# A change to a kernel

A Trainium2 kernel in Tile for eight cores. Each change is traced through the code before it is run; then its result is given, and at the end why.

## The inputs

From the reference program:

~~~python
kernel_name = 'mk_flamingo_gated_d1_seqx_r4_3d1d4a'
~~~

The reference program's inputs, by name, type and shape, before any split over the cores:

~~~text
x: bfloat16 [8, 512, 256]
ctx_1024: bfloat16 [8, 512, 256]
g_xattn: bfloat16 [1]
g_ffn: bfloat16 [1]
L0_xattn_w_q: bfloat16 [256, 256]
L0_xattn_b_q: bfloat16 [256]
L0_xattn_w_k: bfloat16 [256, 256]
L0_xattn_b_k: bfloat16 [256]
L0_xattn_w_v: bfloat16 [256, 256]
L0_xattn_b_v: bfloat16 [256]
L0_xattn_w_o: bfloat16 [256, 256]
L0_xattn_b_o: bfloat16 [256]
L0_ffn_gate_w: bfloat16 [8, 256]
L0_ffn_expert_w: bfloat16 [8, 256, 256]
~~~

## The kernel

This version passes the check below. Lines that stand in the diff are not repeated here, as marked.

~~~python
import numpy as np
import ml_dtypes
import concourse.bass as bass
import concourse.tile as tile
from concourse import mybir
from concourse.libnrt import (
    PhysicalAddress,
    get_dma_mask_from_physical,
    logical_to_physical_core_id,
)
BF = mybir.dt.bfloat16
F32 = mybir.dt.float32
ALU = mybir.AluOpType
ACT = mybir.ActivationFunctionType
# ... lines 15 to 27 stand in the diff
        for half in range(2):
            k = 32 * half + r % 32
# ... lines 30 to 288 stand in the diff
~~~

## The check

Each version is built for the chip and then run in the instruction-level simulator with its race detector on. The run must end, and the outputs must be finite and agree with the reference within bounds. A version can fail by a data race, a semaphore race, a deadlock, NaN or inf, wrong values, a read of memory that it has not written, or a refusal by the build. The simulator fills memory that was never written with NaN and refuses most reads of bytes that still belong to an earlier tile. Tile gives a tile its slot at its first write; tiles of one tag take their slots in the order in which the code first writes them, while other ready work may be reordered; a deadlock over slots is found when the kernel is built. The race detector takes semaphore waits and drains, with what follows from them, as order. Queue order serves between TensorE's matmuls and transposes, except in the row-tile case below; on another engine it does not order a compute instruction's write after an earlier compute instruction's read, whatever the distance. It also counts as data races, when nothing orders them, two engines on one PSUM bank and 32-partition quadrant, reads included; two matmuls from different row tiles of one tiling mode into one bank and quadrant; and two Pool instructions in which different Q7 cores both read or both write the same 16 partitions, the cores being counted from each operand's start partition. A wait on an engine's compute instruction covers its earlier compute instructions. Most reads of SBUF or PSUM bytes last written under another tensor's name are refused, padding included.

## Change 1, to the kernel above

~~~diff
--- before.py
+++ after.py
@@ -15,13 +15,16 @@
 AX = mybir.AxisListType
 ET = mybir.EngineType
 BIG = -1.0e30
+ZLO, ZHI = 1.0e-25, 1.0e30
+CHUNKS = [6, 0, 1, 2, 3, 4, 5, 7]
+ISSUE = None
 def input_shard_spec():
     return {
         "x": (("core_a", "core_b", "hbm"), None, None),
         "ctx_1024": (("core_a", "core_b", "hbm"), None, None),
+        "L0_ffn_expert_w": (("core_a", "core_b", "hbm"), None, None),
     }
 def _constants():
-    ident = np.eye(128, dtype=np.float32)
     maskl = np.zeros((128, 2, 2, 64), np.float32)
     maskr = np.zeros((128, 2, 64), np.float32)
     for r in range(128):
@@ -30,259 +33,502 @@
             maskl[r, half, :, k] = 1.0
             maskr[r, half, :k] = BIG
     par = np.zeros((128, 2), np.float32)
+    pm = np.zeros((128, 2), np.float32)
     for r in range(128):
         par[r, (r // 16) % 2] = 1.0
-    sel = np.zeros((128, 8, 128), np.float32)
-    for e in range(8):
-        sel[e, e, :] = 1.0
-    parts = [ident, maskl.reshape(128, 256), maskr.reshape(128, 128), np.full((128, 64), 1 / 128.0, np.float32), sel.reshape(128, 1024), par]
+        pm[r, r // 64] = 1.0
+    rev = np.broadcast_to(8.0 - np.arange(8, dtype=np.float32), (128, 8))
+    parts = [par, pm, rev, maskl.reshape(128, 256), maskr.reshape(128, 128), np.full((128, 128), 1 / 128.0, np.float32)]
     return np.concatenate(parts, axis=1).astype(ml_dtypes.bfloat16)
+class Recorder:
+    def __init__(self):
+        self.ops = []
+        self.on = True
+        self.unit = 0
+    def add(self, engine, name, call, args, kwargs, reads=(), writes=()):
+        if not self.on:
+            return call(*args, **kwargs)
+        self.ops.append((engine, name, call, args, kwargs, self.unit, reads, writes))
+    def issue(self, order):
+        for i in order or range(len(self.ops)):
+            _, _, call, args, kwargs, _, _, _ = self.ops[i]
+            call(*args, **kwargs)
+        self.on = False
+class Engine:
+    def __init__(self, rec, real, name):
+        self.rec, self.real, self.name = rec, real, name
+    def __getattr__(self, method):
+        call = getattr(self.real, method)
+        return lambda *a, **k: self.rec.add(self.name, method, call, a, k)
 def kernel(tc, ins, outs):
     nc = tc.nc
     out = outs[0]
     groups = [list(range(8))]
-    table = nc.inline_tensor(_constants(), name="consts_tab")
+    consts_np = _constants()
+    nct = consts_np.shape[1]
+    table = nc.inline_tensor(consts_np, name="consts_tab")
+    rec = Recorder()
+    pe, act, dve, pool, sp = (
+        Engine(rec, e, n)
+        for e, n in ((nc.tensor, "PE"), (nc.scalar, "ACT"), (nc.vector, "DVE"), (nc.gpsimd, "POOL"), (nc.sync, "SP"))
+    )
     with (
         tc.sbuf_pool(name="const", bufs=1) as cp,
-        tc.sbuf_pool(name="work", bufs=2) as wp,
-        tc.sbuf_pool(name="pp", bufs=6) as pp,
-        tc.psum_pool(name="ps", bufs=4) as ps_s,
-        tc.psum_pool(name="po", bufs=1) as ps_o,
-        tc.psum_pool(name="pm", bufs=1) as ps_m,
+        tc.sbuf_pool(name="again", bufs=2) as gp,
+        tc.psum_pool(name="ps", bufs=1) as pp,
     ):
-        nct = 128 + 256 + 128 + 64 + 1024 + 2
-        consts = cp.tile([128, nct], BF, name="consts")
+        count = [0]
+        def sb(shape, dt, name):
+            if not rec.on:
+                return gp.tile(shape, dt, name="g_" + name)
+            count[0] += 1
+            return cp.tile(shape, dt, name=f"{name}_{count[0]}")
+        def unit():
+            rec.unit += 1
         x_sb = cp.tile([128, 4, 256], BF, name="x_sb")
         c_sb = cp.tile([128, 4, 256], BF, name="c_sb")
-        nc.sync.dma_start(out=x_sb[:], in_=ins["x"][0].rearrange("(j p) d -> p j d", p=128))
-        nc.scalar.dma_start(out=c_sb[:], in_=ins["ctx_1024"][0].rearrange("(j p) d -> p j d", p=128))
-        nc.sync.dma_start(out=consts[:], in_=table[:])
+        xr = ins["x"][0].rearrange("(j p) d -> p j d", p=128)
+        cr = ins["ctx_1024"][0].rearrange("(j p) d -> p j d", p=128)
+        nc.sync.dma_start(out=x_sb[:, 3], in_=xr[:, 3])
+        nc.scalar.dma_start(out=c_sb[:, 3], in_=cr[:, 3])
+        nc.sync.dma_start(out=x_sb[:, 0], in_=xr[:, 0])
+        nc.scalar.dma_start(out=c_sb[:, 0:3], in_=cr[:, 0:3])
+        nc.sync.dma_start(out=x_sb[:, 1:3], in_=xr[:, 1:3])
         w_sb = {}
-        for i, n in enumerate(("w_q", "w_k", "w_v", "w_o")):
+        def load_w(n, eng):
             t = cp.tile([128, 2, 256], BF, name="sb_" + n)
-            eng = (nc.scalar, nc.sync)[i % 2]
             eng.dma_start(out=t[:], in_=ins["L0_xattn_" + n][:].rearrange("(c p) n -> p c n", p=128))
             w_sb[n] = t
+        load_w("w_k", nc.scalar)
+        load_w("w_q", nc.sync)
+        nc.scalar.preload_act_table_set("natural_log_exp_and_others")
+        consts = cp.tile([128, nct], BF, name="consts")
+        nc.sync.dma_start(out=consts[:], in_=table[:])
+        load_w("w_v", nc.sync)
+        we = cp.tile([128, 2, 256], BF, name="we")
+        nc.sync.dma_start(out=we[:], in_=ins["L0_ffn_expert_w"][0].rearrange("(c p) h -> p c h", p=128))
+        load_w("w_o", nc.sync)
+        wo = w_sb["w_o"]
+        gw = cp.tile([8, 256], BF, name="gw")
+        nc.sync.dma_start(out=gw[:], in_=ins["L0_ffn_gate_w"][:])
+        bvo = cp.tile([128, 2, 256], BF, name="bvo")
+        nc.sync.dma_start(out=bvo[:, 1, :], in_=ins["L0_xattn_b_o"][:].partition_broadcast(128))
+        ident = cp.tile([128, 128], BF, name="ident")
         bqk = cp.tile([128, 2, 2], BF, name="bqk")
+        gg = cp.tile([128, 2], BF, name="gg")
+        nc.gpsimd.memset(ident[:], 1.0)
+        nc.gpsimd.affine_select(out=ident[:], in_=ident[:], pattern=[[-1, 128]], compare_op=ALU.is_equal, fill=0.0, base=0, channel_multiplier=1)
+        nc.gpsimd.dma_start(out=bqk[:, 1, :], in_=ins["L0_xattn_b_k"][:].rearrange("(c p) -> p c", p=128))
         nc.gpsimd.dma_start(out=bqk[:, 0, :], in_=ins["L0_xattn_b_q"][:].rearrange("(c p) -> p c", p=128))
-        nc.gpsimd.dma_start(out=bqk[:, 1, :], in_=ins["L0_xattn_b_k"][:].rearrange("(c p) -> p c", p=128))
-        bvo = cp.tile([128, 2, 256], BF, name="bvo")
         nc.gpsimd.dma_start(out=bvo[:, 0, :], in_=ins["L0_xattn_b_v"][:].partition_broadcast(128))
-        nc.gpsimd.dma_start(out=bvo[:, 1, :], in_=ins["L0_xattn_b_o"][:].partition_broadcast(128))
-        gg = cp.tile([128, 2], BF, name="gg")
         nc.gpsimd.dma_start(out=gg[:, 0:1], in_=ins["g_xattn"][:].partition_broadcast(128))
         nc.gpsimd.dma_start(out=gg[:, 1:2], in_=ins["g_ffn"][:].partition_broadcast(128))
-        gw = cp.tile([8, 256], BF, name="gw")
-        nc.gpsimd.dma_start(out=gw[:], in_=ins["L0_ffn_gate_w"][:])
-        we = cp.tile([128, 8, 2, 256], BF, name="we")
-        for e in range(0, 8, 2):
-            nc.sync.dma_start(out=we[:, e : e + 2], in_=ins["L0_ffn_expert_w"][e : e + 2].rearrange("e (c p) h -> p e c h", p=128))
-        o = 0
-        ident = consts[:, o : o + 128]; o += 128
-        maskl = consts[:, o : o + 256].rearrange("p (a k) -> p a k", a=2); o += 256
-        maskr = consts[:, o : o + 128].rearrange("p (a k) -> p a k", a=2); o += 128
-        c128 = consts[:, o : o + 64]; o += 64
-        sel = consts[:, o : o + 1024].rearrange("p (e m) -> p e m", e=8); o += 1024
-        par = consts[:, o : o + 2]
-        nc.scalar.preload_act_table_set("natural_log_exp_and_others")
+        zero = cp.tile([128, 128], BF, name="zero")
+        nc.vector.memset(zero[:], 0.0)
+        par = consts[:, 0:2]
+        pmask = consts[:, 2:4]
+        rev = consts[:, 4:12]
+        maskl = consts[:, 12:268].rearrange("p (a k) -> p a k", a=2)
+        maskr = consts[:, 268:396].rearrange("p (a k) -> p a k", a=2)
+        c128 = consts[:, 396:524]
+        S = [pp.tile([128, 512], F32, name=f"s{i}") for i in range(4)]
+        O = [pp.tile([128, 512], F32, name=f"o{hc}") for hc in range(2)]
+        M = [pp.tile([128, 512], F32, name=f"m{i}") for i in range(2)]
+        for i in range(24):
+            nc.tensor.matmul(M[1][:, 0:128], lhsT=ident[:], rhs=ident[:], start=True, stop=True)
+        PARTS = [(3, 4), (0, 3)]
+        cT = cp.tile([128, 2, 512], BF, name="cT")
+        xT = cp.tile([128, 2, 512], BF, name="xT")
+        cT2 = cp.tile([128, 2, 8, 2, 64], BF, name="cT2")
         bqkf = cp.tile([128, 2, 2], F32, name="bqkf")
-        nc.vector.tensor_copy(out=bqkf[:], in_=bqk[:])
+        bkm = cp.tile([128, 2, 2], F32, name="bkm")
         parf = cp.tile([128, 2], F32, name="parf")
-        nc.vector.tensor_copy(out=parf[:], in_=par)
-        epsc = cp.tile([128, 1], F32, name="epsc")
-        nc.vector.memset(epsc[:], 1e-5)
-        tg = cp.tile([128, 2], F32, name="tg")
-        nc.scalar.activation(out=tg[:], in_=gg[:], func=ACT.Exp, scale=2.0)
-        nc.vector.tensor_scalar(out=tg[:], in0=tg[:], scalar1=1.0, scalar2=None, op0=ALU.add)
-        nc.vector.reciprocal(out=tg[:], in_=tg[:])
-        nc.vector.tensor_scalar(out=tg[:], in0=tg[:], scalar1=-2.0, scalar2=1.0, op0=ALU.mult, op1=ALU.add)
-        wvp = cp.tile([128, 2, 2, 8, 2, 16], BF, name="wvp")
-        bvp = cp.tile([128, 2, 8, 2, 16], BF, name="bvp")
-        nc.gpsimd.memset(wvp[:], 0.0)
-        nc.gpsimd.memset(bvp[:], 0.0)
+        pool.tensor_copy(out=parf[:], in_=par)
+        pool.tensor_copy(out=bqkf[:], in_=bqk[:])
         for pr in range(2):
-            nc.gpsimd.tensor_copy(
-                out=wvp[:, :, pr, :, pr, :],
-                in_=w_sb["w_v"][:].rearrange("p c (a b d) -> p c a b d", a=8, b=2)[:, :, :, pr, :],
-            )
-            nc.gpsimd.tensor_copy(
-                out=bvp[:, pr, :, pr, :],
-                in_=bvo[:, 0, :].rearrange("p (a b d) -> p a b d", a=8, b=2)[:, :, pr, :],
-            )
-        xb = cp.tile([128, 4, 256], F32, name="xb")
-        tbo = cp.tile([128, 256], F32, name="tbo")
-        nc.gpsimd.tensor_scalar(out=tbo[:], in0=bvo[:, 1, :], scalar1=tg[:, 0:1], scalar2=None, op0=ALU.mult)
-        for j in range(4):
-            nc.gpsimd.tensor_tensor(out=xb[:, j, :], in0=x_sb[:, j, :], in1=tbo[:], op=ALU.add)
-        def layer_norm_stats(src, n, tag):
-            mv = wp.tile([128, n, 2], F32, name="mv" + tag)
-            for j in range(n):
-                st = wp.tile([128, 6], F32, name="st" + tag)
-                nc.vector.bn_stats(out=st[:], in_=src[j])
-                nc.vector.bn_aggr(out=mv[:, j, :], in_=st[:])
-            rs = wp.tile([128, n], F32, name="rs" + tag)
-            nc.scalar.activation(out=rs[:], in_=mv[:, :, 1], func=ACT.Ln, bias=epsc[:])
-            nc.scalar.activation(out=rs[:], in_=rs[:], func=ACT.Exp, scale=-0.5)
-            return mv, rs
-        def transpose8(src, dst):
-            pt = ps_m.tile([128, 2, 512], BF, name="pt")
-            for j in range(4):
+            pool.tensor_scalar(out=bkm[:, pr, :], in0=bqkf[:, 1, :], scalar1=parf[:, pr : pr + 1], scalar2=None, op0=ALU.mult)
+        QT = [cp.tile([128, 512], BF, name=f"q{hc}") for hc in range(2)]
+        KT2 = [cp.tile([128, 8, 2, 64], BF, name=f"k2{hc}") for hc in range(2)]
+        mv = cp.tile([128, 4, 2], F32, name="mva")
+        rs = cp.tile([128, 4], F32, name="rsa")
+        xn = cp.tile([128, 4, 256], BF, name="xn")
+        def transposes(src, bank, j0, j1):
+            unit()
+            t = bank[:].bitcast(BF)[:, 0 : 256 * (j1 - j0)].rearrange("p (a k) -> p a k", a=2)
+            for j in range(j0, j1):
                 for kc in range(2):
-                    nc.tensor.transpose(pt[:, kc, 128 * j : 128 * j + 128], src[:, j, 128 * kc : 128 * kc + 128], ident)
-            nc.scalar.copy(out=dst[:], in_=pt[:])
-        cT = cp.tile([128, 2, 512], BF, name="cT")
-        transpose8(c_sb, cT)
-        mv, rs = layer_norm_stats([x_sb[:, j, :] for j in range(4)], 4, "a")
-        xn = cp.tile([128, 4, 256], BF, name="xn")
-        for j in range(4):
-            nc.vector.tensor_scalar(out=xn[:, j, :], in0=x_sb[:, j, :], scalar1=mv[:, j, 0:1], scalar2=rs[:, j : j + 1], op0=ALU.subtract, op1=ALU.mult)
-        xT = cp.tile([128, 2, 512], BF, name="xT")
-        transpose8(xn, xT)
-        QT, KT2 = [], []
+                    pe.transpose(t[:, kc, 128 * (j - j0) : 128 * (j - j0) + 128], src[:, j, 128 * kc : 128 * kc + 128], ident[:])
+            return t
+        def norm(j):
+            st = cp.tile([128, 6], F32, name=f"st{j}")
+            dve.bn_stats(out=st[:], in_=x_sb[:, j, :])
+            dve.bn_aggr(out=mv[:, j, :], in_=st[:])
+            pool.tensor_scalar(out=rs[:, j : j + 1], in0=mv[:, j, 1:2], scalar1=1e-5, scalar2=-0.5, op0=ALU.add, op1=ALU.pow)
+            dve.tensor_scalar(out=xn[:, j, :], in0=x_sb[:, j, :], scalar1=mv[:, j, 0:1], scalar2=rs[:, j : j + 1], op0=ALU.subtract, op1=ALU.mult)
+        def project(w, src, hc, dst, j0, j1):
+            unit()
+            for kc in range(2):
+                pe.matmul(dst, lhsT=w_sb[w][:, kc, 128 * hc : 128 * hc + 128], rhs=src[:, kc, 128 * j0 : 128 * j1], start=kc == 0, stop=kc == 1)
+        def keys(hc, src, j0, j1, engs):
+            for pr in range(2):
+                o = KT2[hc][:, 2 * j0 : 2 * j1, pr, :]
+                i = src.rearrange("p (c k) -> p c k", k=64)
+                if engs[pr] is act:
+                    act.activation(out=o, in_=i, func=ACT.Identity, scale=parf[:, pr : pr + 1], bias=bkm[:, pr, hc : hc + 1])
+                else:
+                    engs[pr].tensor_scalar(out=o, in0=i, scalar1=parf[:, pr : pr + 1], scalar2=bkm[:, pr, hc : hc + 1], op0=ALU.mult, op1=ALU.add)
+        def queries(hc, src, j0, j1, eng):
+            o = QT[hc][:, 128 * j0 : 128 * j1]
+            if eng is act:
+                act.activation(out=o, in_=src, func=ACT.Identity, bias=bqkf[:, 0, hc : hc + 1])
+            else:
+                eng.tensor_scalar(out=o, in0=src, scalar1=bqkf[:, 0, hc : hc + 1], scalar2=None, op0=ALU.add)
+        t = transposes(c_sb, S[0], 3, 4)
+        act.copy(out=cT[:, :, 384:512], in_=t)
+        norm(3)
+        t = transposes(xn, S[1], 3, 4)
+        dve.tensor_copy(out=xT[:, :, 384:512], in_=t)
         for hc in range(2):
-            pk = ps_s.tile([128, 512], F32, name="s")
-            for kc in range(2):
-                nc.tensor.matmul(pk[:], lhsT=w_sb["w_k"][:, kc, 128 * hc : 128 * hc + 128], rhs=cT[:, kc, :], start=kc == 0, stop=kc == 1)
-            kt = cp.tile([128, 512], BF, name=f"kt{hc}")
-            nc.scalar.activation(out=kt[:], in_=pk[:], func=ACT.Identity, bias=bqkf[:, 1, hc : hc + 1])
-            k2 = cp.tile([128, 8, 2, 64], BF, name=f"k2{hc}")
-            for pr in range(2):
-                nc.vector.tensor_scalar(out=k2[:, :, pr, :], in0=kt[:].rearrange("p (c k) -> p c k", c=8), scalar1=parf[:, pr : pr + 1], scalar2=None, op0=ALU.mult)
-            KT2.append(k2)
+            project("w_k", cT, hc, M[0][:, 128 * hc : 128 * hc + 128], 3, 4)
         for hc in range(2):
-            pq = ps_s.tile([128, 512], F32, name="s")
-            for kc in range(2):
-                nc.tensor.matmul(pq[:], lhsT=w_sb["w_q"][:, kc, 128 * hc : 128 * hc + 128], rhs=xT[:, kc, :], start=kc == 0, stop=kc == 1)
-            q = cp.tile([128, 512], BF, name=f"q{hc}")
-            nc.vector.tensor_scalar(out=q[:], in0=pq[:], scalar1=bqkf[:, 0, hc : hc + 1], scalar2=None, op0=ALU.add)
-            QT.append(q)
-        gwT = cp.tile([128, 2, 8], BF, name="gwT")
-        pg = ps_m.tile([128, 2, 8], BF, name="pt")
+            keys(hc, M[0][:, 128 * hc : 128 * hc + 128], 3, 4, (act, act))
+        for hc in range(2):
+            project("w_q", xT, hc, M[1][:, 128 * hc : 128 * hc + 128], 3, 4)
+        queries(0, M[1][:, 0:128], 3, 4, act)
+        queries(1, M[1][:, 128:256], 3, 4, dve)
+        t = transposes(c_sb, S[2], 0, 3)
+        act.copy(out=cT[:, 0, 0:384], in_=t[:, 0])
+        dve.tensor_copy(out=cT[:, 1, 0:384], in_=t[:, 1])
+        for j in range(3):
+            norm(j)
+        t = transposes(xn, S[3], 0, 3)
+        dve.tensor_copy(out=xT[:, :, 0:384], in_=t)
+        for hc in range(2):
+            project("w_k", cT, hc, O[hc][:, 0:384], 0, 3)
+        keys(0, O[0][:, 0:384], 0, 3, (act, dve))
+        keys(1, O[1][:, 0:384], 0, 3, (act, dve))
+        for hc in range(2):
+            project("w_q", xT, hc, M[hc][:, 0:384], 0, 3)
+        queries(0, M[0][:, 0:384], 0, 3, act)
+        queries(1, M[1][:, 0:384], 0, 3, dve)
         for kc in range(2):
-            nc.tensor.transpose(pg[:, kc, :], gw[:, 128 * kc : 128 * kc + 128], ident[0:8, 0:8])
-        nc.vector.tensor_copy(out=gwT[:], in_=pg[:])
-        weT = cp.tile([128, 8, 2, 256], BF, name="weT")
-        def expert_transpose(e):
-            pt = ps_m.tile([128, 2, 256], BF, name="pt")
-            for hc in range(2):
-                for fc in range(2):
-                    nc.tensor.transpose(pt[:, hc, 128 * fc : 128 * fc + 128], we[:, e, fc, 128 * hc : 128 * hc + 128], ident)
-            nc.vector.tensor_copy(out=weT[:, e], in_=pt[:])
+            pool.tensor_copy(out=cT2[:, kc], in_=cT[:, kc, :].rearrange("p (c k) -> p c k", c=8).unsqueeze(2).broadcast_to([128, 8, 2, 64]))
+        mine = cp.tile([128, 2, 256], BF, name="mine")
         res = cp.tile([128, 4, 256], BF, name="res")
         recv = cp.tile([128, 8, 4, 256], BF, name="recv")
-        coll = tc.collective(replica_groups=groups, shared_outs=[recv[:]], sems=4)
+        recv2 = cp.tile([128, 8, 4, 256], BF, name="recv2")
+        badall = cp.tile([128, 8, 2], BF, name="badall")
+        weT = cp.tile([128, 8, 2, 256], BF, name="weT")
+        coll = tc.collective(replica_groups=groups, shared_outs=[weT[:], recv[:], recv2[:], badall[:]], sems=7)
         cc = coll.__enter__()
-        O = [ps_o.tile([128, 512], F32, name=f"o{hc}") for hc in range(2)]
-        def attend(c):
+        def prep_experts():
+            unit()
+            t = O[1][:].bitcast(BF)[:, 0:512].rearrange("p (a k) -> p a k", a=2)
+            for kc in range(2):
+                for fc in range(2):
+                    pe.transpose(t[:, kc, 128 * fc : 128 * fc + 128], we[:, fc, 128 * kc : 128 * kc + 128], ident[:])
+            dve.tensor_copy(out=mine[:], in_=t)
+            def share():
+                cc.remote_dma_broadcast_einops(weT[:].rearrange("p r c f -> p r (c f)"), mine[:].rearrange("p c f -> p (c f)"), remote_sem=cc.sems[4], repeat="R p f -> S p R f")
+            def arrived():
+                cc.wait_inc(cc.sems[4], 16, acquire=[weT[:]])
+            rec.add("POOL", "share", share, (), {}, [mine[:]], [weT[:]])
+            rec.add("POOL", "arrived", arrived, (), {}, [], [weT[:]])
+        gwT = cp.tile([128, 2, 8], BF, name="gwT")
+        tg = cp.tile([128, 2], F32, name="tg")
+        stw = cp.tile([128, 3, 6], F32, name="stw")
+        mvw = cp.tile([128, 3, 2], F32, name="mvw")
+        wos = cp.tile([128, 2, 256], BF, name="wos")
+        woc = cp.tile([128, 2, 256], BF, name="woc")
+        bos = cp.tile([128, 256], BF, name="bos")
+        boc = cp.tile([128, 256], BF, name="boc")
+        xc = cp.tile([128, 4, 256], BF, name="xc")
+        def prep_consts():
+            unit()
+            pg = O[0][:].bitcast(BF)[:, 0:16].rearrange("p (a k) -> p a k", a=2)
+            for kc in range(2):
+                pe.transpose(pg[:, kc, :], gw[:, 128 * kc : 128 * kc + 128], ident[0:8, 0:8])
+            dve.tensor_copy(out=gwT[:], in_=pg)
+            act.activation(out=tg[:], in_=gg[:], func=ACT.Exp, scale=2.0)
+            dve.tensor_scalar(out=tg[:], in0=tg[:], scalar1=1.0, scalar2=None, op0=ALU.add)
+            dve.reciprocal(out=tg[:], in_=tg[:])
+            dve.tensor_scalar(out=tg[:], in0=tg[:], scalar1=-2.0, scalar2=1.0, op0=ALU.mult, op1=ALU.add)
+            src = [wo[:, 0, :], wo[:, 1, :], bvo[:, 1, :]]
+            for i in range(3):
+                dve.bn_stats(out=stw[:, i, :], in_=src[i])
+            for i in range(3):
+                dve.bn_aggr(out=mvw[:, i, :], in_=stw[:, i, :])
+            for i, (a, b) in enumerate(((wos[:, 0, :], woc[:, 0, :]), (wos[:, 1, :], woc[:, 1, :]), (bos[:], boc[:]))):
+                pool.tensor_scalar(out=a, in0=src[i], scalar1=tg[:, 0:1], scalar2=None, op0=ALU.mult)
+                pool.tensor_scalar(out=b, in0=src[i], scalar1=mvw[:, i, 0:1], scalar2=tg[:, 0:1], op0=ALU.subtract, op1=ALU.mult)
+            for j in range(4):
+                pool.tensor_scalar(out=xc[:, j, :], in0=x_sb[:, j, :], scalar1=mv[:, j, 0:1], scalar2=None, op0=ALU.subtract)
+        P, VP = {}, {}
+        Z = cp.tile([128, 8, 8], F32, name="zall")
+        VS = cp.tile([128, 8, 256], F32, name="vs")
+        def values(c0, c1, bank, eng):
+            for i, c in enumerate((c0, c1)):
+                unit()
+                pv = bank[:, 256 * i : 256 * i + 256]
+                for kc in range(2):
+                    pe.matmul(pv, lhsT=cT2[:, kc, c, :, :].rearrange("p a k -> p (a k)"), rhs=w_sb["w_v"][:, kc, :], start=kc == 0, stop=False)
+                pe.matmul(pv, lhsT=c128, rhs=bvo[:, 0, :], start=False, stop=True)
+            eng.tensor_copy(out=VS[:, c0 : c1 + 1, :].rearrange("p c k -> p (c k)"), in_=bank[:])
+        def qk(c, hc, ps, guard=False):
             n = 512 - 64 * c
-            pv = ps_m.tile([128, 256], F32, name="pv")
-            for pr in range(2):
-                dst = pv[64 * pr : 64 * pr + 64, :]
+            hcs = (0, 1) if c >= 4 else (hc,)
+            d = {}
+            unit()
+            for h in hcs:
+                for p in ps:
+                    d[h, p] = S[p][:, 256 * h : 256 * h + n] if c >= 4 else S[p][:, 0:n]
+                    r = slice(32 * p, 32 * p + 32)
+                    pe.matmul(d[h, p], lhsT=KT2[h][r, c], rhs=QT[h][r, 64 * c :], start=True, stop=False)
+                for half in range(2):
+                    for p in ps:
+                        r = slice(32 * p, 32 * p + 32)
+                        pe.matmul(d[h, p][:, 0:64], lhsT=maskl[r, half, :], rhs=maskr[r, half, :], start=False, stop=half == 1)
+            for p in ps:
+                for h in hcs:
+                    i = 4 * h + p
+                    P[c, i] = sb([128, n], BF, f"p{c}_{i}") if rec.on else gp.tile([128, 512], BF, name=f"g_p{i}")[:, 0:n]
+                    bias = 0.0
+                    if guard:
+                        m = sb([128, 1], F32, f"gm{i}")
+                        dve.tensor_reduce(out=m[:], in_=d[h, p], axis=AX.X, op=ALU.max)
+                        nm = sb([128, 1], F32, f"gn{i}")
+                        dve.tensor_scalar(out=nm[:], in0=m[:], scalar1=-0.25, scalar2=None, op0=ALU.mult)
+                        bias = nm[:]
+                    act.activation(out=P[c, i][:], in_=d[h, p], func=ACT.Exp, scale=0.25, bias=bias, accum_out=Z[:, c, i : i + 1])
+        def scale_values(c, h):
+            hs = slice(4 * h, 4 * h + 4)
+            rz = sb([128, 4], F32, "rz")
+            dve.reciprocal(out=rz[:], in_=Z[:, c, hs])
+            rzm = sb([128, 4, 2], F32, "rzm")
+            dve.tensor_tensor(out=rzm[:], in0=rz[:].unsqueeze(2).broadcast_to([128, 4, 2]), in1=pmask.unsqueeze(1).broadcast_to([128, 4, 2]), op=ALU.mult)
+            VP[c, h] = sb([128, 4, 32], BF, f"vp{h}")
+            dve.tensor_tensor(out=VP[c, h][:].rearrange("p a (b d) -> p (a b) d", b=2), in0=VS[:, c, 128 * h : 128 * h + 128].rearrange("p (a d) -> p a d", d=16), in1=rzm[:].rearrange("p a b -> p (a b)").unsqueeze(2).broadcast_to([128, 8, 16]), op=ALU.mult)
+        def av(c, hc):
+            unit()
+            for p in range(4):
+                r = slice(32 * p, 32 * p + 32)
+                pe.matmul(O[hc][r, 64 * c :], lhsT=VP[c, hc][:, p, :], rhs=P[c, 4 * hc + p][:], start=c == CHUNKS[0], stop=c == CHUNKS[-1], skip_group_check=True, tile_position=(0, 32 * p))
+        def attended(j, e0, e1):
+            tsl = slice(128 * j, 128 * j + 128)
+            ot = sb([128, 2, 128], BF, "ot")
+            for hc, eng in ((0, e0), (1, e1)):
+                (eng.copy if eng is act else eng.tensor_copy)(out=ot[:, hc, :], in_=O[hc][:, tsl])
+            return ot
+        def projected(j, ot, bt, bx):
+            pt = bt[:, 0:256]
+            x1 = bx[:, 0:256]
+            unit()
+            for fc in range(2):
+                fs = slice(128 * fc, 128 * fc + 128)
+                pe.matmul(pt[:, fs], lhsT=xc[:, j, fs], rhs=ident[:], start=True, stop=False)
+                pe.matmul(pt[:, fs], lhsT=boc[:, fs], rhs=c128, start=False, stop=False)
+                for hc in range(2):
+                    pe.matmul(pt[:, fs], lhsT=woc[:, hc, fs], rhs=ot[:, hc, :], start=False, stop=hc == 1)
+            unit()
+            pe.matmul(x1, lhsT=ident[:], rhs=x_sb[:, j, :], start=True, stop=False)
+            pe.matmul(x1, lhsT=c128, rhs=bos[:], start=False, stop=False)
+            for hc in range(2):
+                pe.matmul(x1, lhsT=ot[:, hc, :], rhs=wos[:, hc, :], start=False, stop=hc == 1)
+            return pt, x1
+        def centred(pt, engs):
+            xcT = sb([128, 2, 128], BF, "xcT")
+            if len(engs) == 1:
+                (engs[0].copy if engs[0] is act else engs[0].tensor_copy)(out=xcT[:], in_=pt.rearrange("p (a t) -> p a t", a=2))
+            else:
+                for fc in range(2):
+                    (engs[fc].copy if engs[fc] is act else engs[fc].tensor_copy)(out=xcT[:, fc, :], in_=pt[:, 128 * fc : 128 * fc + 128])
+            return xcT
+        def gate(xcT, bank):
+            psc = bank[:, 256:264]
+            unit()
+            for kc in range(2):
+                pe.matmul(psc, lhsT=xcT[:, kc, :], rhs=gwT[:, kc, :], start=kc == 0, stop=kc == 1)
+            mx = sb([128, 1], F32, "mx")
+            dve.tensor_reduce(out=mx[:], in_=psc, axis=AX.X, op=ALU.max)
+            key = sb([128, 8], F32, "key")
+            dve.scalar_tensor_tensor(out=key[:], in0=psc, scalar=mx[:, 0:1], in1=rev, op0=ALU.is_ge, op1=ALU.mult)
+            km = sb([128, 1], F32, "km")
+            dve.tensor_reduce(out=km[:], in_=key[:], axis=AX.X, op=ALU.max)
+            return km
+        def gate_mask(km):
+            oh = sb([128, 8], BF, "oh")
+            dve.tensor_scalar(out=oh[:], in0=rev, scalar1=km[:, 0:1], scalar2=None, op0=ALU.is_equal)
+            mb = sb([128, 4], BF, "mb")
+            dve.tensor_tensor(out=mb[:], in0=oh[:, 0:4], in1=oh[:, 4:8], op=ALU.add)
+            return mb
+        def scale_of(x1):
+            st = sb([128, 6], F32, "st")
+            dve.bn_stats(out=st[:], in_=x1)
+            m2 = sb([128, 2], F32, "m2v")
+            dve.bn_aggr(out=m2[:], in_=st[:])
+            r = sb([128, 1], F32, "r")
+            s = sb([128, 1], F32, "sc")
+            pool.tensor_scalar(out=r[:], in0=m2[:, 1:2], scalar1=1e-5, scalar2=-0.5, op0=ALU.add, op1=ALU.pow)
+            pool.tensor_tensor(out=s[:], in0=r[:], in1=tg[:, 1:2], op=ALU.mult)
+            return s, m2
+        def experts_masked(mb, xcT, bank):
+            unit()
+            pb = bank[:].rearrange("p (b t) -> p b t", b=4)
+            for b in range(4):
+                pe.matmul(pb[:, b, :], lhsT=mb[:, b : b + 1].broadcast_to([128, 128]), rhs=ident[:], start=True, stop=True)
+            ym = sb([128, 2, 4, 128], BF, "ym")
+            for kc in range(2):
+                dve.tensor_tensor(out=ym[:, kc], in0=pb, in1=xcT[:, kc, :].unsqueeze(1).broadcast_to([128, 4, 128]), op=ALU.mult)
+            pu = bank[:].rearrange("p (a f) -> p a f", a=2)
+            for kc in range(2):
+                for b in range(4):
+                    if b % 2 == 0:
+                        unit()
+                    pe.matmul(pu, lhsT=ym[:, kc, b, :], rhs=weT[:].rearrange("p (a b) c f -> p a b c f", b=4)[:, :, b, kc, :], start=kc == 0 and b == 0, stop=False)
+            for kc in range(2):
+                pe.matmul(pu[:, :, 128 * kc : 128 * kc + 128], lhsT=xcT[:, kc, :], rhs=ident[:].unsqueeze(1).broadcast_to([128, 2, 128]), start=False, stop=kc == 1, skip_group_check=True)
+            return pu
+        def combined(j, km, s, pu, x1):
+            sa = sb([128, 2], F32, "sa")
+            pool.tensor_scalar(out=sa[:, 0:1], in0=km[:], scalar1=4.5, scalar2=s[:, 0:1], op0=ALU.is_ge, op1=ALU.mult)
+            pool.tensor_tensor(out=sa[:, 1:2], in0=s[:], in1=sa[:, 0:1], op=ALU.subtract)
+            t = sb([128, 256], F32, "t")
+            dve.scalar_tensor_tensor(out=t[:], in0=pu[:, 0, :], scalar=sa[:, 0:1], in1=x1, op0=ALU.mult, op1=ALU.add)
+            dve.scalar_tensor_tensor(out=res[:, j, :], in0=pu[:, 1, :], scalar=sa[:, 1:2], in1=t[:], op0=ALU.mult, op1=ALU.add)
+        def finish(j, bt, bx):
+            ot = attended(j, dve, dve)
+            pt, x1 = projected(j, ot, bt, bx)
+            xcT = centred(pt, (dve,))
+            km = gate(xcT, bx)
+            mb = gate_mask(km)
+            x1s = sb([128, 256], F32, "x1s")
+            act.copy(out=x1s[:], in_=x1)
+            s, _ = scale_of(x1)
+            pu = experts_masked(mb, xcT, bt)
+            combined(j, km, s, pu, x1s[:])
+        def finish_last(j, bt, bx, banks):
+            ot = attended(j, dve, act)
+            pt, x1 = projected(j, ot, bt, bx)
+            xcT = centred(pt, (dve, act))
+            us = []
+            for g in range(4):
+                unit()
+                u = banks[g][:].rearrange("p (a f) -> p a f", a=2)
                 for kc in range(2):
-                    nc.tensor.matmul(dst, lhsT=cT[:, kc, 64 * c : 64 * c + 64], rhs=wvp[:, kc, pr], start=kc == 0, stop=False)
-                nc.tensor.matmul(dst, lhsT=c128, rhs=bvp[:, pr], start=False, stop=True)
-            z = wp.tile([128, 8], F32, name="z")
-            P = []
-            for hc in range(2):
-                for p in range(4):
-                    r = slice(32 * p, 32 * p + 32)
-                    s = ps_s.tile([128, 512], F32, name="s")
-                    nc.tensor.matmul(s[:, 0:n], lhsT=KT2[hc][r, c], rhs=QT[hc][r, 64 * c :], start=True, stop=False)
-                    for half in range(2):
-                        nc.tensor.matmul(s[:, 0:64], lhsT=maskl[r, half, :], rhs=maskr[r, half, :], start=False, stop=half == 1)
-                    pe = pp.tile([128, 512], BF, name="pe", bufs=18)
-                    nc.scalar.activation(out=pe[:, 0:n], in_=s[:, 0:n], func=ACT.Exp, scale=0.25, accum_out=z[:, 4 * hc + p : 4 * hc + p + 1])
-                    P.append(pe)
-            rz = wp.tile([128, 8], F32, name="rz")
-            nc.vector.reciprocal(out=rz[:], in_=z[:])
-            vp = wp.tile([128, 8, 32], BF, name="vp")
-            nc.vector.tensor_tensor(out=vp[:], in0=pv[:].rearrange("p (a d) -> p a d", a=8), in1=rz[:].unsqueeze(2).broadcast_to([128, 8, 32]), op=ALU.mult)
-            for hc in range(2):
-                for p in range(4):
-                    r = slice(32 * p, 32 * p + 32)
-                    nc.tensor.matmul(O[hc][r, 64 * c :], lhsT=vp[:, 4 * hc + p, :], rhs=P[4 * hc + p][:, 0:n], start=c == 0, stop=c == 7, skip_group_check=True, tile_position=(0, 32 * p))
-        def finish(j):
-            tsl = slice(128 * j, 128 * j + 128)
-            ot = wp.tile([128, 2, 128], BF, name="ot")
-            for hc in range(2):
-                nc.vector.tensor_copy(out=ot[:, hc, :], in_=O[hc][:, tsl])
-            pa = ps_m.tile([128, 256], F32, name="pv")
-            for hc in range(2):
-                nc.tensor.matmul(pa[:], lhsT=ot[:, hc, :], rhs=w_sb["w_o"][:, hc, :], start=hc == 0, stop=hc == 1)
-            x1 = wp.tile([128, 256], F32, name="x1")
-            nc.vector.scalar_tensor_tensor(out=x1[:], in0=pa[:], scalar=tg[:, 0:1], in1=xb[:, j, :], op0=ALU.mult, op1=ALU.add)
-            mv, rs = layer_norm_stats([x1[:]], 1, "b")
-            y = wp.tile([128, 256], BF, name="y")
-            nc.vector.tensor_scalar(out=y[:], in0=x1[:], scalar1=mv[:, 0, 0:1], scalar2=rs[:, 0:1], op0=ALU.subtract, op1=ALU.mult)
-            py = ps_m.tile([128, 2, 128], BF, name="pt")
-            for kc in range(2):
-                nc.tensor.transpose(py[:, kc, :], y[:, 128 * kc : 128 * kc + 128], ident)
-            yT = wp.tile([128, 2, 128], BF, name="yT")
-            nc.vector.tensor_copy(out=yT[:], in_=py[:])
-            psc = ps_m.tile([128, 8], F32, name="pt")
-            for kc in range(2):
-                nc.tensor.matmul(psc[:], lhsT=yT[:, kc, :], rhs=gwT[:, kc, :], start=kc == 0, stop=kc == 1)
-            sc = wp.tile([128, 8], F32, name="sc")
-            nc.vector.tensor_copy(out=sc[:], in_=psc[:])
-            mx = wp.tile([128, 1], F32, name="mx")
-            nc.vector.tensor_reduce(out=mx[:], in_=sc[:], axis=AX.X, op=ALU.max)
-            oh = wp.tile([128, 8], BF, name="oh")
-            nc.vector.tensor_scalar(out=oh[:], in0=sc[:], scalar1=mx[:, 0:1], scalar2=None, op0=ALU.is_ge)
-            pot = ps_m.tile([8, 128], BF, name="pt")
-            nc.tensor.transpose(pot[:], oh[:], ident)
-            ohT = wp.tile([8, 128], BF, name="ohT")
-            nc.vector.tensor_copy(out=ohT[:], in_=pot[:])
-            ym = wp.tile([128, 8, 2, 128], BF, name="ym")
-            for half in range(2):
-                pb = ps_m.tile([128, 4, 128], F32, name="pt")
-                for e in range(4):
-                    nc.tensor.matmul(pb[:, e, :], lhsT=sel[0:8, 4 * half + e, :], rhs=ohT[:], start=True, stop=True)
-                ob = wp.tile([128, 4, 128], BF, name="ob")
-                nc.scalar.copy(out=ob[:], in_=pb[:])
-                for kc in range(2):
-                    nc.vector.tensor_tensor(
-                        out=ym[:, 4 * half : 4 * half + 4, kc, :],
-                        in0=ob[:],
-                        in1=yT[:, kc, :].unsqueeze(1).broadcast_to([128, 4, 128]),
-                        op=ALU.mult,
-                    )
-            pf = ps_m.tile([128, 256], F32, name="pv")
-            for e in range(8):
-                for kc in range(2):
-                    nc.tensor.matmul(pf[:], lhsT=ym[:, e, kc, :], rhs=weT[:, e, kc, :], start=e == 0 and kc == 0, stop=False, skip_group_check=True)
-            for kc in range(2):
-                nc.tensor.matmul(pf[:, 128 * kc : 128 * kc + 128], lhsT=yT[:, kc, :], rhs=ident, start=False, stop=True, skip_group_check=True)
-            nc.vector.scalar_tensor_tensor(out=res[:, j, :], in0=pf[:], scalar=tg[:, 1:2], in1=x1[:], op0=ALU.mult, op1=ALU.add)
-        def send(j):
+                    pe.matmul(u, lhsT=xcT[:, kc, :], rhs=weT[:, 2 * g : 2 * g + 2, kc, :], start=kc == 0, stop=kc == 1)
+                us += [u[:, 0, :], u[:, 1, :]]
+            km = gate(xcT, bx)
+            s, m2 = scale_of(x1)
+            s1 = sb([128, 1], F32, "s1")
+            pool.tensor_scalar(out=s1[:], in0=s[:], scalar1=1.0, scalar2=None, op0=ALU.add)
+            sm = sb([128, 1], F32, "smn")
+            pool.tensor_scalar(out=sm[:], in0=s[:], scalar1=m2[:, 0:1], scalar2=-1.0, op0=ALU.mult, op1=ALU.mult)
+            base = sb([128, 256], F32, "base")
+            act.activation(out=base[:], in_=x1, func=ACT.Identity, scale=s1[:], bias=sm[:])
+            coef = sb([128, 8], F32, "coef")
+            dve.tensor_scalar(out=coef[:], in0=rev, scalar1=km[:, 0:1], scalar2=s[:, 0:1], op0=ALU.is_equal, op1=ALU.mult)
+            side = bt[:, 0:256]
+            for i, e in enumerate((2, 4, 6)):
+                te = sb([128, 256], BF, "te")
+                act.activation(out=te[:], in_=us[e], func=ACT.Copy, scale=coef[:, e : e + 1])
+                unit()
+                pe.matmul(side, lhsT=ident[:], rhs=te[:], start=i == 0, stop=i == 2)
+            acc = base[:]
+            for e in (0, 1, 3, 5, 7):
+                t = sb([128, 256], F32, "ta")
+                dve.scalar_tensor_tensor(out=t[:], in0=us[e], scalar=coef[:, e : e + 1], in1=acc, op0=ALU.mult, op1=ALU.add)
+                acc = t[:]
+            dve.tensor_tensor(out=res[:, j, :], in0=side, in1=acc, op=ALU.add)
+        def to_root(sem, rv, rows, store):
             for arm in tc.SwitchCoreId([ET.Pool], n=128):
                 rank = arm.logical % 8
                 root = logical_to_physical_core_id(arm.logical - rank, arm.node_id_4, trn_type="TRN2")
                 if rank:
                     pa = PhysicalAddress.from_phys(root, node_id=arm.node_id_4)
                     cc.remote_dma(
-                        recv[:, rank, j, :],
-                        res[:, j, :],
-                        remote_sem=cc.sems[j],
+                        rv(rank),
+                        rows,
+                        remote_sem=sem,
                         pid=pa.pnc,
                         routing_id=pa.rid,
                         dma_engine_mask=get_dma_mask_from_physical(int(arm) % 128, root),
                     )
                 else:
-                    cc.wait_entry_barrier(synchronizes=[recv[:]])
+                    cc.wait_entry_barrier(synchronizes=[rv(slice(0, 8))])
                     inc = 0
                     for r in range(1, 8):
                         src = logical_to_physical_core_id(arm.logical + r, arm.node_id_4, trn_type="TRN2")
                         inc += bin(get_dma_mask_from_physical(src, int(arm) % 128)).count("1")
-                    cc.wait_inc(cc.sems[j], inc, acquire=[recv[:]])
-                    dst = out[:].rearrange("b (j p) d -> j p b d", p=128)[j]
-                    nc.gpsimd.dma_start(out=dst[:, 1:8, :], in_=recv[:, 1:8, j, :])
-                    nc.gpsimd.dma_start(out=dst[:, 0, :], in_=res[:, j, :])
-        for c in range(8):
-            attend(c)
-            if c == 1:
-                for e in range(8):
-                    expert_transpose(e)
-            if c % 2 == 1:
-                finish(c // 2)
-                send(c // 2)
+                    cc.wait_inc(sem, inc, acquire=[rv(slice(0, 8))])
+                    store(nc.gpsimd, slice(1, 8), rv(slice(1, 8)))
+            store(nc.sync, 0, rows)
+        def send_tile(j):
+            def store(eng, b, src):
+                o = out[:].rearrange("b (j p) d -> j p b d", p=128)[j]
+                eng.dma_start(out=o[:, b, :], in_=src)
+            rec.add("POOL", f"send{j}", lambda: to_root(cc.sems[j], lambda r: recv[:, r, j, :], res[:, j, :], store), (), {}, [res[:, j, :]], [recv[:, :, j, :]])
+        def send_all():
+            def store(eng, b, src):
+                o = out[:].rearrange("b (j p) d -> p b j d", p=128)
+                for j in range(4):
+                    eng.dma_start(out=o[:, b, j, :], in_=src[:, :, j, :] if eng is nc.gpsimd else src[:, j, :])
+            to_root(cc.sems[5], lambda r: recv2[:, r, :, :], res[:], store)
+        def check_sums():
+            ge = cp.tile([128, 64], F32, name="ge")
+            ok = cp.tile([128, 64], F32, name="okz")
+            cnt = cp.tile([128, 1], F32, name="cnt")
+            bad = cp.tile([128, 2], BF, name="bad")
+            z = Z[:].rearrange("p a b -> p (a b)")
+            dve.tensor_scalar(out=ge[:], in0=z, scalar1=ZLO, scalar2=None, op0=ALU.is_ge)
+            dve.scalar_tensor_tensor(out=ok[:], in0=z, scalar=ZHI, in1=ge[:], op0=ALU.is_le, op1=ALU.mult, accum_out=cnt[:])
+            dve.tensor_scalar(out=bad[:], in0=cnt[:].broadcast_to([128, 2]), scalar1=-1.0, scalar2=64.0, op0=ALU.mult, op1=ALU.add)
+            def share():
+                cc.remote_dma_broadcast_einops(badall[:], bad[:], remote_sem=cc.sems[6], repeat="R p f -> S p R f")
+            rec.add("POOL", "sharebad", share, (), {}, [bad[:]], [badall[:]])
+        def read_flag():
+            cc.wait_inc(cc.sems[6], 16, acquire=[badall[:]])
+            tot = M[0][0:1, 0:16]
+            nc.tensor.matmul(tot, lhsT=c128[:, 0:1], rhs=badall[:].rearrange("p r f -> p (r f)"), start=True, stop=True)
+            sm = cp.tile([1, 1], F32, name="sm")
+            fl = cp.tile([1, 1], mybir.dt.int32, name="fl")
+            nc.vector.tensor_reduce(out=sm[:], in_=tot, axis=AX.X, op=ALU.max)
+            nc.vector.tensor_scalar(out=fl[:], in0=sm[:], scalar1=0.0, scalar2=None, op0=ALU.is_gt)
+            return nc.values_load(fl[:], min_val=0, max_val=1)
+        lo, hi = [0, 1], [2, 3]
+        VAL = [(6, 7), (0, 1), (2, 3), (4, 5)]
+        done, finished = set(), set()
+        for i, c in enumerate(CHUNKS):
+            for hc in (0, 1) if c < 4 else (0,):
+                qk(c, hc, lo)
+                qk(c, hc, hi)
+            if i == 0:
+                prep_experts()
+                prep_consts()
+                for k, (a, b) in enumerate(VAL):
+                    values(a, b, M[k % 2], dve)
+            for hc in range(2):
+                scale_values(c, hc)
+                av(c, hc)
+            done.add(c)
+            for j in range(3):
+                if set(range(2 * j + 2)) <= done and j not in finished:
+                    finished.add(j)
+                    finish(j, M[0], M[1])
+                    send_tile(j)
+        check_sums()
+        finish_last(3, S[0], S[3], [S[1], S[2], O[0], O[1]])
+        send_tile(3)
+        rec.issue(ISSUE)
+        unsafe = read_flag()
+        with tc.If(unsafe > 0):
+            for c in CHUNKS:
+                for hc in (0, 1) if c < 4 else (0,):
+                    qk(c, hc, lo, guard=True)
+                    qk(c, hc, hi, guard=True)
+                for hc in range(2):
+                    scale_values(c, hc)
+                    av(c, hc)
+            for j in range(4):
+                finish(j, M[0], M[1])
+            send_all()
         coll.__exit__(None, None, None)
~~~

### Trace

1. The hunks, in order.
 - Constants: `ident` and `sel` leave the table. `pm`, `rev` and a 128-wide 1/128 block enter. `"L0_ffn_expert_w"` becomes sharded, one expert per core.
 - `Recorder` and `Engine` defer compute calls until `rec.issue(ISSUE)`; `ISSUE = None` gives recorded order.
 - Pools: `cp` (bufs=1, unique names), `gp` (bufs=2, guard path) and a PSUM pool with S0-S3, O0-O1, M0-M1, eight banks.
 - Loads are split by token tile, and `ident` is built on Pool. 24 warm-up matmuls write `M[1]`.
 - Projections are split into tile 3 and tiles 0-2. Keys fold mask and bias.
 - Collective: four shared outputs and seven semaphores. Experts are broadcast into `weT`.
 - Attention: chunk order `CHUNKS`, S slices, VS/VP values, and row/column-tiled matmuls.
 - Tail: sum check, flag broadcast, `tc.If` guard path, `send_all`.

2. Constants layout. par is 0:2, pm 2:4, rev 4:12, maskl 12:268, maskr 268:396, c128 396:524. 2+2+8+256+128+128 = 524 = `nct`. The slices agree. `rev` holds 8..1, exact in bf16. `ident` is memset to 1, then `affine_select` keeps p-j==0. This closes.

3. PSUM space. Four S, two O and two M tiles of [128,512] F32 take 2 KiB each, eight banks. `bitcast(BF)` gives 1024 columns; tiles 0-2 need 2*384 = 768, which fits. Transposes write bf16 to a bf16 view with even counts. `read_flag` reuses `M[0]`. No ninth tile exists, so this closes.

4. SBUF space, bytes per partition. With `cp` at bufs=1 every `sb` name is unique. P per chunk: 8 tiles of 2n bytes, n = 512-64c. Sum of n is 512+448+...+64 = 2304, times 16 = 36864. VP: 16 tiles of 256 B = 4 KiB. rz and rzm are 16 and 32 B, 16 each. If each pads to 32 B this is about 1 KiB. recv 16 KiB, recv2 16 KiB, weT 8 KiB, VS 8 KiB, cT2 2*8*128*2 = 4 KiB. x_sb, c_sb, xn, xc, cT, xT and res are 2 KiB each, 14 KiB. Weights are 4 KiB, others about 15 KiB. The finishes take ym 2 KiB, t 1 KiB, x1s 1 KiB, others 1.5 KiB, times 3 about 17 KiB. The last takes about 9 KiB. The guard path: P 8 names*1 KiB*2 = 16 KiB, plus about 13 KiB of others. The total is near 180 KiB, below 208 KiB.

5. Does the 24-fold warm-up break anything? Each matmul has start and stop true on `M[1][:, 0:128]`; ident is written first. TensorE order serves. This closes.

6. Are engine operands legal? `pool.tensor_scalar` has SBUF operands everywhere, among them `bkm`, `rs`, `xc`, `sa`, `km` and `s1`. `keys` and `queries` use only act or dve on PSUM. `scale_of` reads `x1` by DVE; `m2` is SBUF. `pow` on Pool with scalars 1e-5 and -0.5 is an arithmetic form about which the Trainium skill does not say more.
 DVE may take one PSUM tensor. `combined`: in0 = `pu`, in1 = `x1s` SBUF. `finish_last`: in0 = `us[e]` PSUM, in1 = `acc` SBUF; `side` PSUM with `acc` SBUF. `experts_masked`: `pb` PSUM, `xcT` SBUF. `gate`: psc PSUM, `rev` SBUF. All hold.

7. Row tiles in `qk`. For p in 0..3, `KT2[h][r, c]` on rows 32p writes bank S[p], all 128 output partitions. Each row tile owns its bank. For c>=4, n is at most 256; h=0 and h=1 use columns 0 and 256 of the same bank, same row tile. Start on h=1 clears the bank's bits after h=0 has ended its group, because the loop finishes one h before... The code runs `for h in hcs` around both inner loops, so h=0's masks (`stop`) come before h=1's start. No accumulation is lost.

8. K=32 row tiles against 128-row matmuls in S banks. S[0] carries c_sb transposes, then qk. A full-array instruction is a different tiling mode; dependencies through the evacuating copy (act reads, qk waits) order them. In `finish_last`, S banks are read by Exp beforehand, so waits exist. This closes.

9. Chunk order and O accumulation. CHUNKS[0] = 6 writes `O[hc][r, 384:]` with start=True, clearing each quadrant of the bank. Chunk 0 then writes columns 0:512 with start False. Columns 0:384 have clear bits, so they overwrite; columns 384:512 add. Chunk 7 is last. Each p writes its own quadrant, with `tile_position=(0, 32p)` and K=128, so these are column tiles, permitted in one bank. Are bits of columns 0:384 clear despite earlier transposes and projections? `first_mm` clears the whole bank on that quadrant, per the Trainium skill's PSUM page. This closes.

10. `attended(j)` reads O before all chunks. Tile j needs chunks 0..2j+1 only, plus 6 and 7 for columns at 384 and above. finish(0) runs after c=1; finish(1) after 3; finish(2) after 5. Later chunks write columns from 64c: chunk 2 writes 128 on. The read of O by DVE against PE's later writes in the same bank is serialised by Tile. Correct causally.

11. Mask and softmax value. `maskr` half is BIG for k' < k, K=32 rows 32p; unchanged. Key bias: (k·par + bk·par) is parity masked, while Q holds both heads. `KT2` at [p, c, pr, k] gives 128 outputs... P has partitions (pr, k). Values: VS partitions (a, k) duplicated by `cT2`, 256 columns (heads). `pmask` selects the half r//64 equal to b; heads order 128h+32p+16b+d gives (a b) d with a=p. VP [.., p, 32] matches output rows 32p+16b+d. Z per partition (pr, k) normalises per key column? Z sums over queries, per key, as in the passing code (`rz` scales `vp`). The two agree.

12. The V bias: `c128` (128x128 of 1/128) times `bvo[:,0]` gives b_v on all rows. `values` for pair (6,7) writes M[0], two 256-wide groups, sequential; second start clears bits of the finished first. This closes.

13. `projected`. `pt[:, fs]` in `bt`; `x1` in `bx[:, 0:256]`, psc in `bx[:, 256:264]`. psc start=True clears bits over bx after x1 is complete; data stay. pt: xc[j]ᵀ via ident, plus boc·c128 (sum over 128 of boc/128), plus woc. Centring of x1 over features: x - mean(x), boc and woc centred rows times tg. Correct. bos, wos for x1 also correct.

14. `experts_masked`: `pb` overwrites bt after `centred` has read pt; ym is read; `pu` overwrites bt. `pu` groups e = a*4+b: `mb[b]` = oh[b]+oh[4+b], and `sa` picks the half by km>=4.5. rev = 8-e, so e<=3 gives km>=5. Right. The residual xcT is added to both halves by step-0 broadcast; kc=0 and kc=1 write columns 128kc of both halves. Final = s*(u+xc)+x1. The baseline adds tg*pf, and its `pf` already includes y. With s = r*tg it agrees.

15. `finish_last`: base = x1*(1+s) - s*mean, so s*xc + x1. `coef` = onehot*s. `us` uses S[1], S[2], O[0], O[1], two experts each, e=2g,2g+1. u's O banks are written after `ot` copies. `side` = bt = S[0] columns 0:256, after `centred`. The sums cover 2,4,6 and 0,1,3,5,7, all eight.

16. Data arrival. `share` on Pool reads `mine`, broadcasts into `weT`; `arrived` waits 16 on sems[4]. `remote_dma_broadcast_einops` with `repeat="R p f -> S p R f"` should place each sender's [p, 512] at its rank in `p r (c f)`. Sixteen from eight ranks is two per sender; badall uses 16 similarly. Is the count right? Two engines per destination per sender would give it; the builder's rule is unseen. Does an entry barrier precede the broadcast? `to_root` has `wait_entry_barrier` on the root; the broadcast has none printed, so its handling lies in an unseen helper.

17. Semaphore reuse: sems 0-3 per tile, 4 experts, 5 resend, 6 flag. Each is waited once. `send_all` uses `recv2`, separate from `recv`, so a fast core in the guard path cannot overwrite a slow root's `recv`. The flag is a max over all ranks' bad counts, so every core branches alike. This is deliberate separation and holds.

18. Is `out` written twice? Only when unsafe; Tile orders DRAM writes. Non-root ranks also execute `store(nc.sync, 0, rows)`: it sits after the `for arm` body? Its indentation is that of `for`, so it runs once on every core, outside the switch. Each core writes its own `res` to row 0 of its `out`. On the root this is right; others' rows 1-7 are unwritten, as they were in the baseline, which wrote nothing there. The SP queue does the store while Pool writes rows 1:8, disjoint.

19. `zero` is memset and never used, harmless. `ge` uses `ZLO`; a masked exp of BIG sums stay positive because each key's own query is unmasked. For chunk c, the diagonal exists. Pad case none.

20. `cc` flag path: `values_load` of `fl` int32 after DVE writes it. `tot` matmul M=1, K=128. The guard tiles in `gp` read P from the same iteration: in the guard, P[c,i] has 2 slots, used at once. This closes.

21. Pool core races: Pool ops all start at partition 0 with 128 partitions, so each core keeps its own 16. Chained Pool `r` then `s` is ordered by Tile. This closes.

22. Weighing. No certain fault follows from the printed lines. The riskiest new access is the broadcast into `weT` with its fixed 16; it is acquired by `cc.wait_inc(cc.sems[4], 16, acquire=[weT[:]])` before any expert matmul. Second is the early read of O between chunks, whose values the column argument in step 10 covers. The forecast is a pass, with the remaining doubt in collective ordering.

Verdict before the run: it passes the check (chance of passing: 72 in 100).

### Result

The version was refused by the build.

~~~text
AssertionError: tensor_scalar on nc.gpsimd: op0=add and op1=pow must each be one of bypass, add, subtract, mult, max, min, is_equal, is_gt, is_ge, is_le, is_lt, the Pool engine's TENSOR_SCALAR op set (neuron-cc: NCC_IXCG966 "Instruction engine check failed (Pool)"; a bit-vector op pair is a Vector-engine-only form there, NCC_IBIR766). not_equal and the bit-vector ops run on nc.vector.tensor_scalar; divide, pow, mod and abs_max on neither engine's tensor_scalar
~~~

## Trying a fix

The message refuses a `tensor_scalar` on `nc.gpsimd` with `op0=add` and `op1=pow`: add is in the listed set, pow is not, and no engine's `tensor_scalar` takes it. Change 1 wrote this pair twice, for `rs` in `norm` and for `r` in `scale_of`. `rec.issue(ISSUE)` follows recorded order, so `norm(3)` reaches the builder first and `scale_of` would fail next. Step 6 remarked on the pair but let it stand. A repair must supply (variance + 1e-5) to the power -0.5 another way. Moving the call to `dve` would be refused too. The passing kernel used an `Ln` activation with an `epsc` bias, then `Exp` with scale -0.5, and the preloaded `natural_log_exp_and_others` set holds both. The other printed `pool.tensor_scalar` calls use only add, subtract, mult and is_ge.

~~~diff
--- before.py
+++ after.py
@@ -126,4 +126,6 @@
         zero = cp.tile([128, 128], BF, name="zero")
         nc.vector.memset(zero[:], 0.0)
+        epsc = cp.tile([128, 1], F32, name="epsc")
+        nc.vector.memset(epsc[:], 1e-5)
         par = consts[:, 0:2]
         pmask = consts[:, 2:4]
@@ -164,5 +166,6 @@
             dve.bn_stats(out=st[:], in_=x_sb[:, j, :])
             dve.bn_aggr(out=mv[:, j, :], in_=st[:])
-            pool.tensor_scalar(out=rs[:, j : j + 1], in0=mv[:, j, 1:2], scalar1=1e-5, scalar2=-0.5, op0=ALU.add, op1=ALU.pow)
+            act.activation(out=rs[:, j : j + 1], in_=mv[:, j, 1:2], func=ACT.Ln, bias=epsc[:])
+            act.activation(out=rs[:, j : j + 1], in_=rs[:, j : j + 1], func=ACT.Exp, scale=-0.5)
             dve.tensor_scalar(out=xn[:, j, :], in0=x_sb[:, j, :], scalar1=mv[:, j, 0:1], scalar2=rs[:, j : j + 1], op0=ALU.subtract, op1=ALU.mult)
         def project(w, src, hc, dst, j0, j1):
@@ -369,5 +372,6 @@
             r = sb([128, 1], F32, "r")
             s = sb([128, 1], F32, "sc")
-            pool.tensor_scalar(out=r[:], in0=m2[:, 1:2], scalar1=1e-5, scalar2=-0.5, op0=ALU.add, op1=ALU.pow)
+            act.activation(out=r[:], in_=m2[:, 1:2], func=ACT.Ln, bias=epsc[:])
+            act.activation(out=r[:], in_=r[:], func=ACT.Exp, scale=-0.5)
             pool.tensor_tensor(out=s[:], in0=r[:], in1=tg[:, 1:2], op=ALU.mult)
             return s, m2
~~~

Both pow calls are gone, and `Ln` then `Exp` gives the same rsqrt that the passing kernel computed. The new `epsc` takes one small SBUF slot, is written once before any use and stays live into the guard path. Tile orders the in-place activations. The remaining risk is a second fault that the build refusal hid, in the broadcasts, the `tc.If` path or the PSUM groups, none of which has yet run. Chance of passing: 72 in 100.

The patched version stopped with an error in the simulator.

~~~text
concourse.bass_interp.WorkerFailure: Worker process crashed during simulation: 1 (exit code 1), 2 (exit code 1), 3 (exit code 1), 4 (exit code 1), 5 (exit code 1), 6 (exit code 1), 7 (exit code 1), 8 (exit code 1)
Worker 1 raised RuntimeError: Attempt to read from psum tensor m0_147 but that data is in the middle of an accumulation group.
(The other workers' errors are in this exception's `raised`, and on stderr.)
~~~

### A second try, on top of the first

The build refusal is gone, and a second fault that it hid now shows. `m0_147` is `M[0]`. The projections, `values`, `pt` and `pb` each close their groups there before a read. In `experts_masked`, eight matmuls write all of `pu` with `stop=False`. The two residual matmuls follow with `skip_group_check=True` and `stop=kc == 1`: the one at columns 0:128 of both halves never stops, and only the one at 128:256 does. `combined` then reads all 256 columns of each half of `pu`, within an open group. The passing kernel stopped both slices and set `skip_group_check` on the wide matmuls too; change 1 altered both. The repair here closes the group opened at full width. Adding the residuals in the middle and ending with a full-width `stop=True` closes every column without widening any skip.

~~~diff
--- before.py
+++ after.py
@@ -389,7 +389,8 @@
                     if b % 2 == 0:
                         unit()
-                    pe.matmul(pu, lhsT=ym[:, kc, b, :], rhs=weT[:].rearrange("p (a b) c f -> p a b c f", b=4)[:, :, b, kc, :], start=kc == 0 and b == 0, stop=False)
-            for kc in range(2):
-                pe.matmul(pu[:, :, 128 * kc : 128 * kc + 128], lhsT=xcT[:, kc, :], rhs=ident[:].unsqueeze(1).broadcast_to([128, 2, 128]), start=False, stop=kc == 1, skip_group_check=True)
+                    pe.matmul(pu, lhsT=ym[:, kc, b, :], rhs=weT[:].rearrange("p (a b) c f -> p a b c f", b=4)[:, :, b, kc, :], start=kc == 0 and b == 0, stop=kc == 1 and b == 3)
+                if kc == 0:
+                    for fc in range(2):
+                        pe.matmul(pu[:, :, 128 * fc : 128 * fc + 128], lhsT=xcT[:, fc, :], rhs=ident[:].unsqueeze(1).broadcast_to([128, 2, 128]), start=False, stop=False, skip_group_check=True)
             return pu
         def combined(j, km, s, pu, x1):
~~~

The first matmul covers all 512 columns of the bank and sets their bits, so the residuals add, and the last one covers the same columns with `stop=True` before `combined` reads. The sum has the same ten terms in another order, a difference of fp32 rounding. No tile or count changes. What remains open is whatever lies behind this read: `finish_last`, the sends, the flag and the `tc.If` path, which the run had perhaps not reached. Chance of passing: 70 in 100.

The patched version passed the check.

The run confirms that both faults are cured for the check (the patched version was not run on a chip); the two parts of the last edit, the stop on the last wide matmul and the residuals moved before it, stand in one hunk and were not tested apart. No order beyond data needs is added; Pool gives up the inverse square root to ScalarE. Two slips: "`scale_of` would fail next", but `norm(0)` comes before it; "the same ten terms", but ten matmuls add nine terms to each column of `pu`.

## Why change 1 failed

Two rules decide the case. On `nc.gpsimd`, each op of `tensor_scalar` must come from a fixed list. Before the change `layer_norm_stats` computed the inverse square root with activations, so the list was never tested against `pow`.

The second rule is about PSUM: for the simulator, a read must not fall inside an accumulation group that a `start=True` without `skip_group_check=True` opened and no counted stop closed. The `av` matmuls into `O` all carry that flag, and `attended` reads `O` between them without an error. Before the change every matmul into `pf` carried `skip_group_check=True` and both residual slices stopped. In `qk`, a stop on columns 0:64 is enough for a read of all n, so it was not the missing stop at 0:128 but the skip flag on the residuals that kept the group open: their one stop did not count. A full-width last matmul without that flag closes it. The Trainium skill's PSUM page says that a stop flag has no observable effect on hardware and that a synchronised read within a group is allowed, so this second fault is one for the check, and the last edit alone quiets the check without mending anything that a chip would meet.

On a chip. The build refuses this version, so no program exists and nothing reaches a chip.

The trace in hindsight. Step 6 went wrong. It asked whether the Pool operands are legal, reached `pow`, left it open and then ended "All hold." It had checked memory (SBUF, not PSUM) but not whether the instruction has the operation. The diff gave a warning: the removed `layer_norm_stats` used `ACT.Ln` and `ACT.Exp`, and no line of the kernel before the change used `pow`.

Step 14 followed the columns and the values of `pu` rightly but not its `stop` flags, and so passed over the second fault. Steps 7, 9 and 12 had followed starts and stops or cleared bits for other groups.

Step 16 left the count of 16 open; it is right, since each `repeat=` push here, into an SBUF tile, adds 2 per sender to every receiver's semaphore, 16 over eight. Its "waits 16" is loose: `cc.wait_inc` as called here only declares the count, and the later reads of `weT` wait for it. Step 22 then ranked the broadcast as the riskiest access and never listed the unresolved `pow`.

To carry over. When a change moves arithmetic to Pool's `tensor_scalar`, check each ALU op against what that instruction accepts on that engine, as well as where its operands lie; `pow` is refused there on both Pool and VectorE. When it rewrites a matmul group, follow its start, stop and skip flags up to the read, not just its columns.
